# A change to a kernel

A Trainium2 kernel in raw Bass. Each change is traced through the code before it is run; then its result is given, and at the end why.

## The inputs

From the reference program:

~~~python
kernel_name = 'mk_xattn_ffn_d1_seqx_r8_256f14'
~~~

The reference program's inputs, by name, type and shape:

~~~text
x: float32 [8, 128, 256]
ctx_2048: float32 [8, 128, 256]
mask_BxS2_bk0: bool [8, 128]
L0_ffn_wa: float32 [256, 16]
L0_ffn_rg: float32 [16, 256, 128]
L0_ffn_rgb: float32 [16, 128]
L0_ffn_rw1: float32 [16, 256, 128]
L0_ffn_rb1: float32 [16, 128]
L0_ffn_rw2: float32 [16, 128, 256]
L0_ffn_rb2: float32 [16, 256]
L0_ffn_sg: float32 [2, 256, 128]
L0_ffn_sgb: float32 [2, 128]
L0_ffn_sw1: float32 [2, 256, 128]
L0_ffn_sb1: float32 [2, 128]
L0_ffn_sw2: float32 [2, 128, 256]
L0_ffn_sb2: float32 [2, 256]
~~~

## The kernel

This version passes the check below. Lines that stand in the diff are not repeated here, as marked.

~~~python
from contextlib import ExitStack
import concourse.bass as bass
from concourse import mybir
# ... lines 4 to 9 stand in the diff
EPS = 1e-5
NEG = -1e30
def xattn_moe(nc, x, ctx_mem, mask, wa, rg, rgb, rw1, rb1, rw2, rb2, sg, sgb, sw1, sb1, sw2, sb2, out):
    T, S, D = x.shape
    E, _, F = rg.shape
    SH = sg.shape[0]
    EA = E + SH
    KC = D // P
# ... lines 18 to 26 stand in the diff
        def sb(name, shape, dt=F32):
            return stack.enter_context(nc.sbuf_tensor(name, shape, dt))
        def sem(name):
            return stack.enter_context(nc.semaphore(name))
        bank = [stack.enter_context(nc.psum_tensor(f"bank{i}", [P, 512], F32)) for i in range(8)]
        ident = sb("ident", [P, P])
        power = sb("power", [P, T])
        ones_row = sb("ones_row", [1, P])
        expert_no = sb("expert_no", [P, T, E])
        xs = sb("xs", [P, T, D])
        mem = sb("mem", [P, T, D])
        mask_row = sb("mask_row", [1, T * P], U8)
        wa_sb = sb("wa_sb", [P, KC, E])
        bias_rows = sb("bias_rows", [2 * EA, F])
        b2_rows = sb("b2_rows", [EA, D])
        shut_row = sb("shut_row", [1, T * P])
        any_row = sb("any_row", [1, T])
        any_open = sb("any_open", [P, T])
        stats = sb("stats", [P, T, 6])
        mean_var = sb("mean_var", [P, T, 2])
        var_eps = sb("var_eps", [P, T])
        rstd = sb("rstd", [P, T])
        xn = sb("xn", [P, T, D])
        xm_t = sb("xm_t", [P, T, 4, P])
        row_max = sb("row_max", [P, T])
        neg_max = sb("neg_max", [P, T])
        probs = sb("probs", [P, T, P])
        prob_sum = sb("prob_sum", [P, T])
        prob_inv = sb("prob_inv", [P, T])
        prob_scale = sb("prob_scale", [P, T])
        probs_t = sb("probs_t", [P, T, P])
        acc = sb("acc", [P, T, D])
        stats2 = sb("stats2", [P, T, 6])
        mean_var2 = sb("mean_var2", [P, T, 2])
        var_eps2 = sb("var_eps2", [P, T])
        rstd2 = sb("rstd2", [P, T])
        hn = sb("hn", [P, T, D])
        hn_t = sb("hn_t", [P, KC, T * P])
        logits = sb("logits", [P, T, E])
        hit = sb("hit", [P, T, E])
        place = sb("place", [P, T, E])
        best = sb("best", [P, 2, T])
        best_no = sb("best_no", [P, 2, T])
        chosen = sb("chosen", [P, 2, T, E])
        rest = sb("rest", [P, T, E])
        exp_neg = sb("exp_neg", [P, 2, T])
        one_plus = sb("one_plus", [P, 2, T])
        gate_sum = sb("gate_sum", [P, T])
        gate_inv = sb("gate_inv", [P, T])
        share = sb("share", [P, 2, T])
        part = sb("part", [P, 2, T, E])
# ... lines 78 to 87 stand in the diff
        consts = sem("consts")
        power_made = sem("power_made")
        eps_made = sem("eps_made")
        eps2_made = sem("eps2_made")
        x_in = [sem("x_in0"), sem("x_in1")]
        mem_in = [sem("mem_in0"), sem("mem_in1")]
        mask_in = sem("mask_in")
        small_in = sem("small_in")
        w_in = [sem("w_in0"), sem("w_in1")]
        out_done = sem("out_done")
        shut_made = sem("shut_made")
        any_summed = sem("any_summed")
        any_made = sem("any_made")
        stat_made = sem("stat_made")
        aggr_made = sem("aggr_made")
        rstd_made = sem("rstd_made")
        xn_made = sem("xn_made")
        xm_turned = sem("xm_turned")
        xm_copied = sem("xm_copied")
        scores_made = sem("scores_made")
        max_made = sem("max_made")
        neg_made = sem("neg_made")
        probs_made = sem("probs_made")
        probs_turned = sem("probs_turned")
        probs_copied = sem("probs_copied")
        inv_made = sem("inv_made")
        scale_made = sem("scale_made")
        read_made = sem("read_made")
        h_made = sem("h_made")
        stat2_made = sem("stat2_made")
        aggr2_made = sem("aggr2_made")
        rstd2_made = sem("rstd2_made")
        hn_made = sem("hn_made")
        hn_turned = sem("hn_turned")
        hn_copied = sem("hn_copied")
        logits_made = sem("logits_made")
        route = sem("route")
        gate_exp = sem("gate_exp")
        combine_made = sem("combine_made")
        combine_turned = sem("combine_turned")
        combine_copied = sem("combine_copied")
        bias_turned = sem("bias_turned")
        bias_copied = sem("bias_copied")
# ... lines 131 to 137 stand in the diff
        y_made = sem("y_made")
        down_made = sem("down_made")
        down_added = sem("down_added")
        block = stack.enter_context(nc.Block())
        @block.sync
        def _(sp):
            for g, (a, b) in enumerate(((0, FIRST), (FIRST, T))):
                sp.dma_start(xs[:, a:b, :], x[a:b].rearrange("t p d -> p t d")).then_inc(x_in[g], 16)
                sp.dma_start(mem[:, a:b, :], ctx_mem[a:b].rearrange("t p d -> p t d")).then_inc(mem_in[g], 16)
                if g == 0:
                    sp.dma_start(mask_row[:, :], mask.rearrange("(o t) m -> o (t m)", o=1)).then_inc(mask_in, 16)
            sp.dma_start(wa_sb[:, :, :], wa.rearrange("(c p) e -> p c e", p=P)).then_inc(small_in, 16)
            for row, src in ((0, rgb), (E, sgb), (EA, rb1), (EA + E, sb1)):
                sp.dma_start(bias_rows[row:row + src.shape[0], :], src).then_inc(small_in, 16)
            sp.dma_start(b2_rows[0:E, :], rb2).then_inc(small_in, 16)
            sp.dma_start(b2_rows[E:EA, :], sb2).then_inc(small_in, 16)
            def load_expert(j, g, w1, w2):
                sp.dma_start(wg[:, j, :, :], g.rearrange("o (c p) f -> p (o c) f", p=P)).then_inc(w_in[j], 16)
                sp.dma_start(wu[:, j, :, :], w1.rearrange("o (c p) f -> p (o c) f", p=P)).then_inc(w_in[j], 16)
# ... lines 157 to 172 stand in the diff
                               pattern=[[-1, P]], channel_multiplier=1).then_inc(consts, 1)
            pool.memset(ones_row[:, :], 1.0).then_inc(consts, 1)
# ... lines 175 to 180 stand in the diff
                pool.wait_ge(mv_sem, b)
                pool.tensor_scalar(ve[:, a:b], mv[:, a:b, 1], EPS, None, ALU.add).then_inc(ve_sem, 1)
                pool.wait_ge(ve_sem, 1 if a == 0 else 2)
                pool.tensor_tensor(rs[:, a:b], ve[:, a:b], power[:, a:b], ALU.pow).then_inc(rs_sem, 1)
            for a, b in ((0, FIRST), (FIRST, T)):
                inverse_deviation(mean_var, var_eps, rstd, aggr_made, eps_made, rstd_made, a, b)
            inverse_deviation(mean_var2, var_eps2, rstd2, aggr2_made, eps2_made, rstd2_made, 0, T)
# ... lines 188 to 196 stand in the diff
                if t == 0:
                    pe.wait_ge(mem_in[0], 16)
                if t == FIRST:
                    pe.wait_ge(mem_in[1], 16)
                if t >= 2:
                    pe.wait_ge(xm_copied, t - 1)
                for c in range(KC):
                    pe.transpose(bank[t % 2][:, (KC + c) * P:(KC + c + 1) * P], mem[:, t, c * P:(c + 1) * P],
                                 ident[:, :])
                pe.wait_ge(xn_made, t + 1)
                for c in range(KC):
                    mm = pe.transpose(bank[t % 2][:, c * P:(c + 1) * P], xn[:, t, c * P:(c + 1) * P], ident[:, :])
                mm.then_inc(xm_turned, 1)
            for t in range(T):
                pe.wait_ge(xm_copied, t + 1)
                if t >= 2:
                    pe.wait_ge(probs_made, t - 1)
                for c in range(KC):
                    pe.matmul(bank[2 + t % 2][:, 0:P], xm_t[:, t, c, :], xm_t[:, t, KC + c, :],
                              start=(c == 0), stop=False)
                pe.matmul(bank[2 + t % 2][:, 0:P], ones_row[:, :], shut_row[:, t * P:(t + 1) * P],
                          start=False, stop=True).then_inc(scores_made, 1)
            for t in range(T):
                pe.wait_ge(probs_made, t + 1)
                if t >= 2:
                    pe.wait_ge(probs_copied, t - 1)
                pe.transpose(bank[4 + t % 2][:, 0:P], probs[:, t, :], ident[:, :]).then_inc(probs_turned, 1)
            pe.wait_ge(any_made, 1)
            for t in range(T):
                pe.wait_ge(probs_copied, t + 1)
                if t >= 2:
                    pe.wait_ge(h_made, t - 1)
                pe.matmul(bank[6 + t % 2][:, 0:D], probs_t[:, t, :], mem[:, t, :],
                          start=True, stop=True).then_inc(read_made, 1)
            pe.wait_ge(small_in, 7 * 16)
            pe.transpose(bank[4][:, 0:2 * EA], bias_rows[:, :], ident[0:2 * EA, 0:2 * EA]).then_inc(bias_turned, 1)
            for t in range(T):
                pe.wait_ge(hn_made, t + 1)
                if t >= 2:
                    pe.wait_ge(hn_copied, t - 1)
                for c in range(KC):
                    mm = pe.transpose(bank[t % 2][:, c * P:(c + 1) * P], hn[:, t, c * P:(c + 1) * P], ident[:, :])
                mm.then_inc(hn_turned, 1)
            for t in range(T):
                pe.wait_ge(hn_copied, t + 1)
                for c in range(KC):
# ... lines 243 to 293 stand in the diff
        @block.scalar
        def _(act):
            def copy_inputs(t, j):
                act.wait_ge(xm_turned, t + 1)
                act.copy(xm_t[:, t, :, :], bank[j][:, :]).then_inc(xm_copied, 1)
            each_tile(copy_inputs)
            def exp_scores(t, j):
                act.wait_ge(neg_made, t + 1)
                act.activation(probs[:, t, :], bank[2 + j][:, 0:P], ACT.Exp,
                               bias=neg_max[:, t:t + 1], scale=SCALE,
                               accum_out=prob_sum[:, t:t + 1]).then_inc(probs_made, 1)
            each_tile(exp_scores)
            def copy_probs(t, j):
                act.wait_ge(probs_turned, t + 1)
                act.copy(probs_t[:, t, :], bank[4 + j][:, 0:P]).then_inc(probs_copied, 1)
            each_tile(copy_probs)
            act.wait_ge(bias_turned, 1)
            act.copy(bias_t[:, :], bank[4][:, 0:2 * EA]).then_inc(bias_copied, 1)
            def copy_hn(t, j):
                act.wait_ge(hn_turned, t + 1)
                act.copy(hn_t[:, :, t * P:(t + 1) * P],
                         bank[j][:, 0:D].rearrange("p (c s) -> p c s", c=KC)).then_inc(hn_copied, 1)
            each_tile(copy_hn)
            act.wait_ge(route, ROUTE_BEST)
            act.activation(exp_neg[:, :, :], best[:, :, :], ACT.Exp, scale=-1.0).then_inc(gate_exp, 1)
# ... lines 319 to 340 stand in the diff
            dve.tensor_scalar(shut_row[:, :], mask_row[:, :], -NEG / SCALE, NEG / SCALE,
                              ALU.mult, ALU.add).then_inc(shut_made, 1)
            dve.tensor_reduce(any_row[:, :], mask_row[:, :].rearrange("o (t m) -> o t m", t=T), AX.X,
                              ALU.max).then_inc(shut_made, 1)
            def layernorm(src, st, mv, rs, dst, st_sem, mv_sem, rs_sem, dst_sem, a, b, before=None):
                def moments(t, j):
                    if before is not None:
                        before(t, j)
                    dve.bn_stats(st[:, t, :], src[:, t, :]).then_inc(st_sem, 1)
                    dve.wait_ge(st_sem, t + 1)
                    dve.bn_aggr(mv[:, t, :], st[:, t, :]).then_inc(mv_sem, 1)
                each_tile(moments, a, b)
                dve.wait_ge(rs_sem, 1 if a == 0 else 2)
                def normalise(t, j):
                    dve.tensor_scalar(dst[:, t, :], src[:, t, :],
                                      mv[:, t, 0:1], rs[:, t:t + 1],
                                      ALU.subtract, ALU.mult).then_inc(dst_sem, 1)
                each_tile(normalise, a, b)
            for g, (a, b) in enumerate(((0, FIRST), (FIRST, T))):
                dve.wait_ge(x_in[g], 16)
                layernorm(xs, stats, mean_var, rstd, xn, stat_made, aggr_made, rstd_made, xn_made, a, b)
            dve.wait_ge(any_summed, 1)
            dve.tensor_copy(any_open[:, :], bank[7][:, 0:T]).then_inc(any_made, 1)
            def maxima(t, j):
                dve.wait_ge(scores_made, t + 1)
                dve.tensor_reduce(row_max[:, t:t + 1], bank[2 + j][:, 0:P], AX.X, ALU.max).then_inc(max_made, 1)
                dve.wait_ge(max_made, t + 1)
                dve.tensor_scalar(neg_max[:, t:t + 1], row_max[:, t:t + 1], -SCALE, None,
                                  ALU.mult).then_inc(neg_made, 1)
            each_tile(maxima)
            dve.wait_ge(probs_made, T)
            dve.reciprocal(prob_inv[:, :], prob_sum[:, :]).then_inc(inv_made, 1)
            dve.wait_ge(inv_made, 1)
            dve.wait_ge(any_made, 1)
            dve.tensor_tensor(prob_scale[:, :], prob_inv[:, :], any_open[:, :], ALU.mult).then_inc(scale_made, 1)
            dve.wait_ge(scale_made, 1)
            def add_readout(t, j):
                dve.wait_ge(read_made, t + 1)
                dve.scalar_tensor_tensor(out=acc[:, t, :], in0=bank[6 + j][:, 0:D],
                                         scalar=prob_scale[:, t:t + 1], in1=xs[:, t, :],
                                         op0=ALU.mult, op1=ALU.add).then_inc(h_made, 1)
                dve.wait_ge(h_made, t + 1)
            layernorm(acc, stats2, mean_var2, rstd2, hn, stat2_made, aggr2_made, rstd2_made, hn_made, 0, T,
                      before=add_readout)
            step = [0]
            def routed(ins):
                step[0] += 1
# ... lines 388 to 394 stand in the diff
            for k in range(2):
                src = logits if k == 0 else rest
                routed(dve.tensor_reduce(best[:, k, :], src[:, :, :], AX.X, ALU.max))
                dve.wait_ge(route, step[0])
                routed(dve.tensor_tensor(hit[:, :, :], src[:, :, :], over_experts(best[:, k, :]), ALU.is_lt))
                dve.wait_ge(route, step[0])
                routed(dve.scalar_tensor_tensor(out=place[:, :, :], in0=hit[:, :, :], scalar=float(E),
                                                in1=expert_no[:, :, :], op0=ALU.mult, op1=ALU.add))
                dve.wait_ge(route, step[0])
                routed(dve.tensor_reduce(best_no[:, k, :], place[:, :, :], AX.X, ALU.min))
                dve.wait_ge(route, step[0])
                routed(dve.tensor_tensor(chosen[:, k, :, :], expert_no[:, :, :], over_experts(best_no[:, k, :]),
                                         ALU.is_equal))
                dve.wait_ge(route, step[0])
                if k == 0:
                    routed(dve.scalar_tensor_tensor(out=rest[:, :, :], in0=chosen[:, 0, :, :], scalar=-3e38,
# ... lines 411 to 416 stand in the diff
            routed(dve.reciprocal(exp_neg[:, :, :], one_plus[:, :, :]))
            dve.wait_ge(route, step[0])
            routed(dve.tensor_tensor(gate_sum[:, :], exp_neg[:, 0, :], exp_neg[:, 1, :], ALU.add))
            dve.wait_ge(route, step[0])
            routed(dve.reciprocal(gate_inv[:, :], gate_sum[:, :]))
            dve.wait_ge(route, step[0])
            for k in range(2):
                routed(dve.tensor_tensor(share[:, k, :], exp_neg[:, k, :], gate_inv[:, :], ALU.mult))
            dve.wait_ge(route, step[0])
            for k in range(2):
                routed(dve.tensor_tensor(part[:, k, :, :], chosen[:, k, :, :], over_experts(share[:, k, :]),
                                         ALU.mult))
            dve.wait_ge(route, step[0])
            dve.tensor_tensor(combine[:, :, 0:E], part[:, 0, :, :], part[:, 1, :, :],
# ... lines 431 to 465 stand in the diff
_OUTS = [((8, 128, 256), "float32")]
def kernel(**inputs):
    import numpy as _np
    import concourse.bacc as _bacc
    from concourse import mybir as _mybir
    from concourse.bass_utils import run_bass_kernel_spmd as _run
    nc = _bacc.Bacc("TRN2", target_bir_lowering=False, num_devices=1)
    arrays, args = {}, []
    for name in _INS:
        a = _np.ascontiguousarray(inputs[name])
        arrays[f"in_{name}_dram"] = a
        args.append(nc.dram_tensor(f"in_{name}_dram", a.shape, _mybir.dt.from_np(a.dtype), kind="ExternalInput").ap())
    for i, (shape, dtype) in enumerate(_OUTS):
        dt = _mybir.dt.from_np(_np.dtype(dtype))
        args.append(nc.dram_tensor(f"out_{i}_dram", shape, dt, kind="ExternalOutput").ap())
    xattn_moe(nc, *args)
    r = _run(nc, [arrays], core_ids=[0])
    got = tuple(r.results[0][f"out_{i}_dram"] for i in range(len(_OUTS)))
    return got[0]
~~~

## The check

Each version is built for the chip and then run in the instruction-level simulator with its race detector on. The run must end, and the outputs must be finite and agree with the reference within bounds. A version can fail by a data race, a semaphore race, a deadlock, NaN or inf, wrong values, a read of memory that it has not written, or a refusal by the build. The simulator fills memory that was never written with NaN and refuses most reads of bytes that still belong to an earlier tile.

## Change 1, to the kernel above

~~~diff
--- before.py
+++ after.py
@@ -4,6 +4,9 @@
 P = 128
 F32 = mybir.dt.float32
 U8 = mybir.dt.uint8
+I32 = mybir.dt.int32
+U32 = mybir.dt.uint32
+BF16 = mybir.dt.bfloat16
 ALU = mybir.AluOpType
 ACT = mybir.ActivationFunctionType
 AX = mybir.AxisListType
@@ -18,9 +21,17 @@
     HALF = T * P // 2
     SCALE = float(D) ** -0.5
     FIRST = 2
+    K = 2
+    SLOT_READ = 5
+    CONSTS = 10
+    ROUTED_LOADS = 5 * E // 4 + 2
     ROUTE_BEST = 12
-    def col_of(e):
-        return E + e if isinstance(e, int) else e - SH
+    NT = K * T + E - 1
+    RING = 4
+    LAST_LAG = 3
+    PEELED = 7
+    TURNS = (NT - PEELED) // RING
+    assert NT == PEELED + RING * TURNS
     assert S == P and F == P and D == 2 * P and SH == 2 and E % 2 == 0
     stack = ExitStack()
     with stack:
@@ -78,10 +89,40 @@
         combine = sb("combine", [P, T, EA])
         combine_t = sb("combine_t", [EA, T * P])
         bias_t = sb("bias_t", [P, 2 * EA])
-        bias_now = sb("bias_now", [P, 2])
-        wg = sb("wg", [P, 2, KC, F])
-        wu = sb("wu", [P, 2, KC, F])
-        wd = sb("wd", [P, 2, D])
+        wg = sb("wg", [P, SH, KC, F])
+        wu = sb("wu", [P, SH, KC, F])
+        wd = sb("wd", [P, SH, D])
+        before = sb("before", [P, P])
+        ones = sb("ones", [P, P])
+        fill_mark = sb("fill_mark", [P, E, T])
+        lower = sb("lower", [P, E, E])
+        tile_no = sb("tile_no", [1, NT, E])
+        taken = sb("taken", [P, T, E])
+        fills = sb("fills", [P, E, T])
+        tiles = sb("tiles", [P, E])
+        tiles_before = sb("tiles_before", [P, E, E])
+        base = sb("base", [P, E])
+        end = sb("end", [1, E])
+        past = sb("past", [1, NT, E])
+        tile_expert_f = sb("tile_expert_f", [1, NT])
+        tile_expert = sb("tile_expert", [1, NT], I32)
+        slot_of = sb("slot_of", [P, T, E])
+        slot_part = sb("slot_part", [P, K, T, E])
+        slot = sb("slot", [P, K, T], U32)
+        zeros = sb("zeros", [P, D])
+        w_gu = sb("w_gu", [P, KC, E, 2 * F])
+        w_d = sb("w_d", [P, E, D])
+        bias_gu = sb("bias_gu", [P, E, 2 * F])
+        slots_in = sb("slots_in", [P, RING, D])
+        slots_t = sb("slots_t", [P, 2, KC, P])
+        biased = sb("biased", [P, 2, 2 * F])
+        r_gated = sb("r_gated", [P, 2, F])
+        r_y = sb("r_y", [P, 2, F])
+        r_yt = sb("r_yt", [P, 2, P])
+        r_out = sb("r_out", [P, RING, D])
+        picked = xm_t[:, :, :, :].rearrange("p t (k c) s -> p k t (c s)", k=K)
+        slots_dram = nc.dram_tensor("slots_dram", [NT * P, D], F32).ap()
+        expert_out_dram = nc.dram_tensor("expert_out_dram", [NT * P, D], F32).ap()
         gated = sb("gated", [P, 2, HALF])
         y_t = sb("y_t", [P, 2, HALF])
         ident_made = sem("ident_made")
@@ -131,7 +172,29 @@
         hn_added = sem("hn_added")
         b2_made = sem("b2_made")
         b2_added = sem("b2_added")
-        bias_picked = sem("bias_picked")
+        zeros_made = sem("zeros_made")
+        slots_cleared = sem("slots_cleared")
+        routed_in = sem("routed_in")
+        taken_made = sem("taken_made")
+        ranks_made = sem("ranks_made")
+        slot_step = sem("slot_step")
+        slot_made = sem("slot_made")
+        tile_expert_made = sem("tile_expert_made")
+        slots_sent = sem("slots_sent")
+        slots_read = [sem(f"slots_read{j}") for j in range(RING)]
+        slots_turned = sem("slots_turned")
+        slots_copied = sem("slots_copied")
+        r_up_made = sem("r_up_made")
+        r_biased = sem("r_biased")
+        r_gelu_made = sem("r_gelu_made")
+        r_y_made = sem("r_y_made")
+        r_y_turned = sem("r_y_turned")
+        r_y_copied = sem("r_y_copied")
+        r_down_made = sem("r_down_made")
+        r_out_copied = sem("r_out_copied")
+        r_out_sent = [sem(f"r_out_sent{j}") for j in range(RING)]
+        picked_in = [sem(f"picked_in{i}") for i in range(K * T)]
+        picked_added = sem("picked_added")
         gate_made = sem("gate_made")
         up_made = sem("up_made")
         gelu_made = sem("gelu_made")
@@ -157,16 +220,50 @@
                 sp.dma_start(wd[:, j, :], w2.rearrange("o f d -> f (o d)")).then_inc(w_in[j], 16)
             for j in range(SH):
                 load_expert(j, sg[j:j + 1], sw1[j:j + 1], sw2[j:j + 1])
-            with sp.Fori(0, E // 2) as n:
-                for j in range(2):
-                    sp.wait_ge(down_made, 8 * n + 4 * (j + 1))
-                    e = bass.ds(2 * n + j, 1)
-                    load_expert(j, rg[e], rw1[e], rw2[e])
-            sp.wait_ge(down_added, 8 * EA)
-            sp.dma_start(out.rearrange("t p d -> p t d"), acc[:, :, :]).then_inc(out_done, 16)
-            sp.wait_ge(out_done, 16)
+            sp.wait_ge(zeros_made, 1)
+            sp.dma_start(slots_dram.rearrange("(i p) d -> p i d", p=P),
+                         zeros[:, :].rearrange("p (o d) -> p o d", o=1).broadcast_to([P, NT, D])).then_inc(slots_cleared, 16)
+            for e in range(0, E, 4):
+                for c in range(KC):
+                    sp.dma_start(w_gu[:, c, e:e + 4, 0:F],
+                                 rg[e:e + 4, c * P:(c + 1) * P, :].rearrange("e p f -> p e f")).then_inc(routed_in, 16)
+                    sp.dma_start(w_gu[:, c, e:e + 4, F:2 * F],
+                                 rw1[e:e + 4, c * P:(c + 1) * P, :].rearrange("e p f -> p e f")).then_inc(routed_in, 16)
+                sp.dma_start(w_d[:, e:e + 4, :], rw2[e:e + 4].rearrange("e f d -> f e d")).then_inc(routed_in, 16)
+            for half, src in enumerate((rgb, rb1)):
+                sp.dma_start(bias_gu[:, :, half * F:(half + 1) * F],
+                             src.rearrange("(o e) f -> o e f", o=1).broadcast_to([P, E, F])).then_inc(routed_in, 16)
+            def read_slots(n, c):
+                t = RING * n + c
+                sp.dma_start(slots_in[:, c % RING, :],
+                             slots_dram[bass.ds(t * P, P), :]).then_inc(slots_read[c % RING], 16)
+            def send_out(n, c):
+                t = RING * n + c
+                sp.wait_ge(r_out_copied, t + 1)
+                sp.dma_start(expert_out_dram[bass.ds(t * P, P), :],
+                             r_out[:, c % RING, :]).then_inc(r_out_sent[c % RING], 16)
+            def step(n, c):
+                sp.wait_ge(slots_turned, RING * n + c + 1)
+                read_slots(n, c + RING)
+                send_out(n, c - LAST_LAG)
+            sp.wait_ge(slots_sent, 16 * K * T)
+            for c in range(RING):
+                read_slots(0, c)
+            for c in range(LAST_LAG):
+                sp.wait_ge(slots_turned, c + 1)
+                read_slots(0, c + RING)
+            with sp.Fori(0, (NT - PEELED) // RING) as n:
+                for c in range(LAST_LAG, LAST_LAG + RING):
+                    step(n, c)
+            for c in range(NT - PEELED, NT):
+                send_out(0, c)
+            for t in range(T):
+                sp.wait_ge(picked_added, K * (t + 1))
+                sp.dma_start(out[t], acc[:, t, :]).then_inc(out_done, 16)
+            sp.wait_ge(out_done, 16 * T)
         @block.gpsimd
         def _(pool):
+            pool.memset(zeros[:, :], 0.0).then_inc(zeros_made, 1)
             pool.memset(ident[:, :], 0.0).then_inc(ident_made, 1)
             pool.wait_ge(ident_made, 1)
             pool.affine_select(out=ident[:, :], in_=ident[:, :], compare_op=ALU.not_equal, fill=1.0, base=0,
@@ -175,6 +272,18 @@
             pool.iota(expert_no[:, :, :], pattern=[[0, T], [1, E]], base=0, channel_multiplier=0,
                       allow_small_or_imprecise_dtypes=True).then_inc(consts, 1)
             pool.memset(combine[:, :, E:EA], 1.0).then_inc(consts, 1)
+            pool.memset(ones[:, :], 1.0).then_inc(consts, 1)
+            pool.wait_ge(consts, 5)
+            pool.affine_select(out=before[:, :], in_=ones[:, :], compare_op=ALU.is_gt, fill=0.0, base=0,
+                               pattern=[[1, P]], channel_multiplier=-1).then_inc(consts, 1)
+            pool.iota(fill_mark[:, :, :], pattern=[[0, E], [P, T]], base=0, channel_multiplier=0,
+                      allow_small_or_imprecise_dtypes=True).then_inc(consts, 1)
+            pool.memset(lower[:, :, :], 1.0).then_inc(consts, 1)
+            pool.iota(tile_no[:, :, :], pattern=[[1, NT], [0, E]], base=0, channel_multiplier=0,
+                      allow_small_or_imprecise_dtypes=True).then_inc(consts, 1)
+            pool.wait_ge(consts, 9)
+            pool.affine_select(out=lower[:, :, :], in_=lower[:, :, :], compare_op=ALU.is_gt, fill=0.0, base=0,
+                               pattern=[[1, E], [-1, E]], channel_multiplier=0).then_inc(consts, 1)
             pool.memset(power[:, :], -0.5).then_inc(power_made, 1)
             pool.wait_ge(power_made, 1)
             def inverse_deviation(mv, ve, rs, mv_sem, ve_sem, rs_sem, a, b):
@@ -188,9 +297,24 @@
             for t in range(T):
                 pool.wait_ge(hn_made, t + 1)
                 pool.tensor_tensor(acc[:, t, :], acc[:, t, :], hn[:, t, :], ALU.add).then_inc(hn_added, 1)
+            pool.wait_ge(slots_cleared, 16)
+            pool.wait_ge(slot_made, 1)
+            for t in range(T):
+                for k in range(K):
+                    pool.indirect_dma_start(
+                        out=slots_dram[:, :], out_offset=bass.IndirectOffsetOnAxis(ap=slot[:, k, t:t + 1], axis=0),
+                        in_=hn[:, t, :], in_offset=None).then_inc(slots_sent, 16)
+            for j in range(RING):
+                pool.wait_ge(r_out_sent[j], 16 * len(range(j, NT, RING)))
+            for t in range(T):
+                for k in range(K):
+                    pool.indirect_dma_start(
+                        out=picked[:, k, t, :], out_offset=None, in_=expert_out_dram[:, :],
+                        in_offset=bass.IndirectOffsetOnAxis(ap=slot[:, k, t:t + 1], axis=0)
+                    ).then_inc(picked_in[K * t + k], 16)
         @block.tensor
         def _(pe):
-            pe.wait_ge(consts, 4)
+            pe.wait_ge(consts, CONSTS)
             pe.wait_ge(shut_made, 2)
             pe.matmul(bank[7][:, 0:T], ones_row[:, :], any_row[:, :], start=True, stop=True).then_inc(any_summed, 1)
             for t in range(T):
@@ -243,51 +367,126 @@
                     mm = pe.matmul(bank[2][:, t * E:(t + 1) * E], hn_t[:, c, t * P:(t + 1) * P], wa_sb[:, c, :],
                                    start=(c == 0), stop=(c == KC - 1))
             mm.then_inc(logits_made, 1)
-            pe.wait_ge(combine_made, 2)
-            pe.wait_ge(bias_copied, 1)
-            for t in range(T):
-                mm = pe.transpose(bank[4 + t // 4][0:EA, (t % 4) * P:(t % 4 + 1) * P], combine[:, t, :], ident[:, :])
-            mm.then_inc(combine_turned, 1)
-            pe.wait_ge(combine_copied, 2)
-            for t in range(T):
-                if t >= 4:
-                    pe.wait_ge(b2_added, t - 3)
-                pe.matmul(bank[4 + t % 4][:, 0:D], combine_t[:, t * P:(t + 1) * P], b2_rows[:, :],
-                          start=True, stop=True).then_inc(b2_made, 1)
-            def expert(n, j, first):
-                e = 2 * n + j
-                pe.wait_ge(w_in[j], 48 * (n + 1))
-                for h in range(2):
-                    if not first:
-                        pe.wait_ge(gelu_made, 2 * (e - 1) + h + 1)
-                    for c in range(KC):
-                        mm = pe.matmul(bank[h][:, :], wg[:, j, c, :], hn_t[:, c, h * HALF:(h + 1) * HALF],
-                                       start=(c == 0), stop=(c == KC - 1))
-                    mm.then_inc(gate_made, 1)
-                    if not first:
-                        pe.wait_ge(y_made, 2 * (e - 1) + h + 1)
-                    for c in range(KC):
-                        mm = pe.matmul(bank[2 + h][:, :], wu[:, j, c, :], hn_t[:, c, h * HALF:(h + 1) * HALF],
-                                       start=(c == 0), stop=(c == KC - 1))
-                    mm.then_inc(up_made, 1)
+            def combine_biases():
+                pe.wait_ge(combine_made, 2)
+                for t in range(T):
+                    mm = pe.transpose(bank[4 + t // 4][0:EA, (t % 4) * P:(t % 4 + 1) * P], combine[:, t, :],
+                                      ident[:, :])
+                mm.then_inc(combine_turned, 1)
+                pe.wait_ge(combine_copied, 2)
+                for t in range(T):
+                    if t >= 4:
+                        pe.wait_ge(b2_added, t - 3)
+                    pe.matmul(bank[4 + t % 4][:, 0:D], combine_t[:, t * P:(t + 1) * P], b2_rows[:, :],
+                              start=True, stop=True).then_inc(b2_made, 1)
+            def ranks():
+                pe.wait_ge(taken_made, 1)
+                pe.matmul(bank[7][:, 0:T * E], before[:, :], taken[:, :, :], start=True, stop=False,
+                          skip_group_check=True)
+                for t in range(T):
+                    mm = pe.matmul(bank[7][:, (t + 1) * E:(T + 1) * E], ones[:, :],
+                                   taken[:, t:t + 1, :].broadcast_to([P, T - t, E]),
+                                   start=False, stop=(t == T - 1), skip_group_check=True)
+                mm.then_inc(ranks_made, 1)
+            def shared_up(e, h):
+                if e:
+                    pe.wait_ge(gelu_made, 2 * (e - 1) + h + 1)
+                for c in range(KC):
+                    mm = pe.matmul(bank[h][:, :], wg[:, e, c, :], hn_t[:, c, h * HALF:(h + 1) * HALF],
+                                   start=(c == 0), stop=(c == KC - 1))
+                mm.then_inc(gate_made, 1)
+                if e:
+                    pe.wait_ge(y_made, 2 * (e - 1) + h + 1)
+                for c in range(KC):
+                    mm = pe.matmul(bank[2 + h][:, :], wu[:, e, c, :], hn_t[:, c, h * HALF:(h + 1) * HALF],
+                                   start=(c == 0), stop=(c == KC - 1))
+                mm.then_inc(up_made, 1)
+            def shared_down(e):
                 for t in range(T):
                     q, r = t // (T // 2), t % (T // 2)
                     if r == 0:
                         pe.wait_ge(y_made, 2 * e + q + 1)
                     if t % 2 == 0:
-                        if first:
+                        if e == 0:
                             pe.wait_ge(b2_added, T)
                         else:
                             pe.wait_ge(down_added, 8 * (e - 1) + t + 2)
                     mm = pe.matmul(bank[4 + t // 2][:, (t % 2) * D:(t % 2 + 1) * D],
-                                   y_t[:, q, r * P:(r + 1) * P], wd[:, j, :], start=True, stop=True)
+                                   y_t[:, q, r * P:(r + 1) * P], wd[:, e, :], start=True, stop=True)
                     if t % 2:
                         mm.then_inc(down_made, 1)
-            for j in range(SH):
-                expert(0, j, j == 0)
-            with pe.Fori(1, EA // 2) as n:
-                for j in range(2):
-                    expert(n, j, False)
+            pe.wait_ge(w_in[0], 48)
+            shared_up(0, 0)
+            ranks()
+            shared_up(0, 1)
+            pe.wait_ge(bias_copied, 1)
+            pe.wait_ge(slot_step, SLOT_READ)
+            combine_biases()
+            shared_down(0)
+            pe.wait_ge(w_in[1], 48)
+            shared_up(1, 0)
+            shared_up(1, 1)
+            shared_down(1)
+            def turn_slots(n, c):
+                t = RING * n + c
+                pe.wait_ge(slots_read[c % RING], 16 * (n + c // RING + 1))
+                if isinstance(t, int) and t < 2:
+                    pe.wait_ge(gelu_made, 2 * SH)
+                else:
+                    pe.wait_ge(slots_copied, t - 1)
+                for k in range(KC):
+                    mm = pe.transpose(bank[c % 2][:, k * P:(k + 1) * P], slots_in[:, c % RING, k * P:(k + 1) * P],
+                                      ident[:, :])
+                mm.then_inc(slots_turned, 1)
+            def routed_up(n, c, e):
+                t = RING * n + c
+                pe.wait_ge(slots_copied, t + 1)
+                if isinstance(t, int) and t < 2:
+                    pe.wait_ge(y_made, 2 * SH)
+                else:
+                    pe.wait_ge(r_biased, t - 1)
+                for k in range(KC):
+                    mm = pe.matmul(bank[2 + c % 2][:, 0:2 * F], slots_t[:, c % 2, k, :],
+                                   w_gu[:, k, bass.ds(e, 1), :], start=(k == 0), stop=(k == KC - 1))
+                mm.then_inc(r_up_made, 1)
+            def routed_down(n, c, e):
+                t = RING * n + c
+                pe.wait_ge(r_y_copied, t + 1)
+                if isinstance(t, int) and t < 2:
+                    pe.wait_ge(down_added, T * SH)
+                else:
+                    pe.wait_ge(r_out_copied, t - 1)
+                pe.matmul(bank[6 + c % 2][:, 0:D], r_yt[:, c % 2, :], w_d[:, bass.ds(e, 1), :],
+                          start=True, stop=True).then_inc(r_down_made, 1)
+            def turn_y(n, c):
+                t = RING * n + c
+                pe.wait_ge(r_y_made, t + 1)
+                if isinstance(t, int) and t < 2:
+                    pe.wait_ge(down_added, T * SH)
+                else:
+                    pe.wait_ge(r_y_copied, t - 1)
+                pe.transpose(bank[4 + c % 2][:, 0:P], r_y[:, c % 2, :], ident[:, :]).then_inc(r_y_turned, 1)
+            def expert_of(n, c):
+                return pe.value_load(tile_expert[0:1, bass.ds(RING * n + c, 1)], min_val=0, max_val=E - 1)
+            def step(n, c):
+                s = c if isinstance(n, int) else None
+                if s is None or s < NT:
+                    turn_slots(n, c)
+                if s is None or 1 <= s < NT + 1:
+                    routed_up(n, c - 1, expert_of(n, c - 1))
+                if s is None or s >= LAST_LAG:
+                    routed_down(n, c - LAST_LAG, expert_of(n, c - LAST_LAG))
+                if s is None or 2 <= s < NT + 2:
+                    turn_y(n, c - 2)
+            pe.wait_ge(tile_expert_made, 1)
+            pe.wait_ge(routed_in, 16 * ROUTED_LOADS)
+            for c in range(PEELED):
+                step(0, c)
+            with pe.Fori(0, TURNS) as n:
+                for c in range(PEELED, PEELED + RING):
+                    step(n, c)
+            for c in range(NT, NT + LAST_LAG):
+                step(0, c)
         def each_tile(step, first=0, last=T):
             for t in range(first, last):
                 step(t, t % 2)
@@ -319,22 +518,46 @@
             act.wait_ge(combine_turned, 1)
             for q in range(2):
                 act.copy(combine_t[:, q * HALF:(q + 1) * HALF], bank[4 + q][0:EA, :]).then_inc(combine_copied, 1)
-            def expert(n, j, first):
-                e = 2 * n + j
-                act.wait_ge(gelu_made, 2 * e)
-                act.copy(bias_now[:, j:j + 1], bias_t[:, bass.ds(col_of(e), 1)]).then_inc(bias_picked, 1)
+            for e in range(SH):
                 for h in range(2):
-                    act.wait_ge(bias_picked, e + 1)
                     act.wait_ge(gate_made, 2 * e + h + 1)
-                    if not first:
+                    if e:
                         act.wait_ge(y_made, 2 * (e - 1) + h + 1)
                     act.activation(gated[:, h, :], bank[h][:, :], ACT.Gelu,
-                                   bias=bias_now[:, j:j + 1]).then_inc(gelu_made, 1)
-            for j in range(SH):
-                expert(0, j, j == 0)
-            with act.Fori(1, EA // 2) as n:
-                for j in range(2):
-                    expert(n, j, False)
+                                   bias=bias_t[:, E + e:E + e + 1]).then_inc(gelu_made, 1)
+            def copy_slots(n, c):
+                t = RING * n + c
+                act.wait_ge(slots_turned, t + 1)
+                if not isinstance(t, int) or t >= 2:
+                    act.wait_ge(r_up_made, t - 1)
+                act.copy(slots_t[:, c % 2, :, :], bank[c % 2][:, 0:D]).then_inc(slots_copied, 1)
+            def routed_gelu(n, c):
+                t = RING * n + c
+                act.wait_ge(r_biased, t + 1)
+                if not isinstance(t, int) or t >= 2:
+                    act.wait_ge(r_y_made, t - 1)
+                act.activation(r_gated[:, c % 2, :], biased[:, c % 2, 0:F], ACT.Gelu).then_inc(r_gelu_made, 1)
+            def copy_out(n, c):
+                t = RING * n + c
+                act.wait_ge(r_down_made, t + 1)
+                if not isinstance(t, int) or t >= RING:
+                    act.wait_ge(r_out_sent[c % RING], 16 * (n + c // RING))
+                act.copy(r_out[:, c % RING, :], bank[6 + c % 2][:, 0:D]).then_inc(r_out_copied, 1)
+            def step(n, c):
+                s = c if isinstance(n, int) else None
+                if s is None or s < NT:
+                    copy_slots(n, c)
+                if s is None or 1 <= s < NT + 1:
+                    routed_gelu(n, c - 1)
+                if s is None or s >= LAST_LAG:
+                    copy_out(n, c - LAST_LAG)
+            for c in range(PEELED):
+                step(0, c)
+            with act.Fori(0, TURNS) as n:
+                for c in range(PEELED, PEELED + RING):
+                    step(n, c)
+            for c in range(NT, NT + LAST_LAG):
+                step(0, c)
         @block.vector
         def _(dve):
             dve.wait_ge(mask_in, 16)
@@ -388,7 +611,7 @@
                 ins.then_inc(route, 1)
             def over_experts(v):
                 return v.rearrange("p (t o) -> p t o", o=1).broadcast_to([P, T, E])
-            dve.wait_ge(consts, 4)
+            dve.wait_ge(consts, CONSTS)
             dve.wait_ge(logits_made, 1)
             routed(dve.tensor_copy(logits[:, :, :], bank[2][:, 0:T * E]))
             dve.wait_ge(route, 1)
@@ -411,6 +634,8 @@
                                                     in1=logits[:, :, :], op0=ALU.mult, op1=ALU.add))
                     dve.wait_ge(route, step[0])
             assert step[0] == ROUTE_BEST
+            dve.wait_ge(consts, CONSTS)
+            dve.tensor_tensor(taken[:, :, :], chosen[:, 0, :, :], chosen[:, 1, :, :], ALU.add).then_inc(taken_made, 1)
             dve.wait_ge(gate_exp, 1)
             routed(dve.tensor_scalar(one_plus[:, :, :], exp_neg[:, :, :], 1.0, None, ALU.add))
             dve.wait_ge(route, step[0])
@@ -431,35 +656,102 @@
                               ALU.add).then_inc(combine_made, 1)
             dve.wait_ge(combine_made, 1)
             dve.sem_inc(combine_made, 1)
+            done = [0]
+            def slotted(ins):
+                done[0] += 1
+                ins.then_inc(slot_step, 1)
+                dve.wait_ge(slot_step, done[0])
+            dve.wait_ge(ranks_made, 1)
+            counts = bank[7][:, T * E:(T + 1) * E]
+            slotted(dve.tensor_tensor(fills[:, :, :], counts.rearrange("p (e o) -> p e o", o=1).broadcast_to([P, E, T]),
+                                      fill_mark[:, :, :], ALU.is_gt))
+            slotted(dve.tensor_reduce(tiles[:, :], fills[:, :, :], AX.X, ALU.add))
+            slotted(dve.tensor_tensor(tiles_before[:, :, :], lower[:, :, :],
+                                      tiles[:, :].rearrange("p (o f) -> p o f", o=1).broadcast_to([P, E, E]), ALU.mult))
+            slotted(dve.tensor_reduce(base[:, :], tiles_before[:, :, :], AX.X, ALU.add))
+            slotted(dve.scalar_tensor_tensor(out=slot_of[:, :, :],
+                                             in0=base[:, :].rearrange("p (o e) -> p o e", o=1).broadcast_to([P, T, E]),
+                                             scalar=float(P), in1=bank[7][:, 0:T * E].rearrange("p (t e) -> p t e", t=T),
+                                             op0=ALU.mult, op1=ALU.add))
+            assert done[0] == SLOT_READ
+            for k in range(K):
+                slotted(dve.tensor_tensor(slot_part[:, k, :, :], chosen[:, k, :, :], slot_of[:, :, :], ALU.mult))
+            dve.tensor_reduce(slot[:, :, :], slot_part[:, :, :, :], AX.X, ALU.add).then_inc(slot_made, 1)
+            slotted(dve.tensor_tensor(end[:, :], base[0:1, :], tiles[0:1, :], ALU.add))
+            slotted(dve.tensor_tensor(past[:, :, :], end[:, :].rearrange("p (o e) -> p o e", o=1).broadcast_to([1, NT, E]),
+                                      tile_no[:, :, :], ALU.is_le))
+            slotted(dve.tensor_reduce(tile_expert_f[:, :], past[:, :, :], AX.X, ALU.add))
+            dve.tensor_scalar(tile_expert[:, :], tile_expert_f[:, :], float(E - 1), None,
+                              ALU.min).then_inc(tile_expert_made, 1)
             for t in range(T):
                 dve.wait_ge(b2_made, t + 1)
                 dve.wait_ge(hn_added, t + 1)
                 dve.tensor_tensor(acc[:, t, :], bank[4 + t % 4][:, 0:D], acc[:, t, :], ALU.add).then_inc(b2_added, 1)
-            def expert(n, j, first):
-                e = 2 * n + j
+            for e in range(SH):
                 for h in range(2):
                     dve.wait_ge(up_made, 2 * e + h + 1)
                     dve.wait_ge(gelu_made, 2 * e + h + 1)
-                    if not first:
+                    if e:
                         dve.wait_ge(down_made, 4 * (e - 1) + 2 * h + 2)
                     dve.scalar_tensor_tensor(out=y_t[:, h, :], in0=bank[2 + h][:, :],
-                                             scalar=bias_t[:, bass.ds(EA + col_of(e), 1)], in1=gated[:, h, :],
+                                             scalar=bias_t[:, EA + E + e:EA + E + e + 1], in1=gated[:, h, :],
                                              op0=ALU.add, op1=ALU.mult).then_inc(y_made, 1)
                 for t in range(T):
                     if t % 2 == 0:
                         dve.wait_ge(down_made, 4 * e + t // 2 + 1)
-                    if first:
+                    if e == 0:
                         dve.wait_ge(b2_added, t + 1)
                     else:
                         dve.wait_ge(down_added, 8 * (e - 1) + t + 1)
-                    dve.scalar_tensor_tensor(out=acc[:, t, :], in0=bank[4 + t // 2][:, (t % 2) * D:(t % 2 + 1) * D],
-                                             scalar=combine[:, t, bass.ds(col_of(e), 1)], in1=acc[:, t, :],
-                                             op0=ALU.mult, op1=ALU.add).then_inc(down_added, 1)
-            for j in range(SH):
-                expert(0, j, j == 0)
-            with dve.Fori(1, EA // 2) as n:
-                for j in range(2):
-                    expert(n, j, False)
+                    dve.tensor_tensor(acc[:, t, :], bank[4 + t // 2][:, (t % 2) * D:(t % 2 + 1) * D], acc[:, t, :],
+                                      ALU.add).then_inc(down_added, 1)
+            def add_bias(n, c, e):
+                t = RING * n + c
+                dve.wait_ge(r_up_made, t + 1)
+                if not isinstance(t, int) or t >= 2:
+                    dve.wait_ge(r_y_made, t - 1)
+                dve.tensor_tensor(biased[:, c % 2, :], bank[2 + c % 2][:, 0:2 * F],
+                                  bias_gu[:, bass.ds(e, 1), :].rearrange("p o f -> p (o f)"), ALU.add).then_inc(r_biased, 1)
+            def multiply(n, c):
+                t = RING * n + c
+                dve.wait_ge(r_biased, t + 1)
+                dve.wait_ge(r_gelu_made, t + 1)
+                if not isinstance(t, int) or t >= 2:
+                    dve.wait_ge(r_y_turned, t - 1)
+                dve.tensor_tensor(r_y[:, c % 2, :], r_gated[:, c % 2, :], biased[:, c % 2, F:2 * F],
+                                  ALU.mult).then_inc(r_y_made, 1)
+            def copy_y(n, c):
+                t = RING * n + c
+                dve.wait_ge(r_y_turned, t + 1)
+                if not isinstance(t, int) or t >= 2:
+                    dve.wait_ge(r_down_made, t - 1)
+                dve.tensor_copy(r_yt[:, c % 2, :], bank[4 + c % 2][:, 0:P]).then_inc(r_y_copied, 1)
+            def step(n, c):
+                s = c if isinstance(n, int) else None
+                if s is None or 1 <= s < NT + 1:
+                    e = dve.value_load(tile_expert[0:1, bass.ds(RING * n + c - 1, 1)], min_val=0, max_val=E - 1)
+                    add_bias(n, c - 1, e)
+                    multiply(n, c - 1)
+                if s is None or 2 <= s < NT + 2:
+                    copy_y(n, c - 2)
+            dve.wait_ge(tile_expert_made, 1)
+            dve.wait_ge(routed_in, 16 * ROUTED_LOADS)
+            for c in range(PEELED):
+                step(0, c)
+            with dve.Fori(0, TURNS) as n:
+                for c in range(PEELED, PEELED + RING):
+                    step(n, c)
+            for c in range(NT, NT + LAST_LAG):
+                step(0, c)
+            for t in range(T):
+                for k in range(K):
+                    dve.wait_ge(picked_in[K * t + k], 16)
+                    if k == 0:
+                        dve.wait_ge(down_added, T * (SH - 1) + t + 1)
+                    else:
+                        dve.wait_ge(picked_added, K * t + k)
+                    dve.scalar_tensor_tensor(out=acc[:, t, :], in0=picked[:, k, t, :], scalar=share[:, k, t:t + 1],
+                                             in1=acc[:, t, :], op0=ALU.mult, op1=ALU.add).then_inc(picked_added, 1)
 _INS = ["x", "ctx_2048", "mask_BxS2_bk0", "L0_ffn_wa", "L0_ffn_rg", "L0_ffn_rgb", "L0_ffn_rw1", "L0_ffn_rb1",
         "L0_ffn_rw2", "L0_ffn_rb2", "L0_ffn_sg", "L0_ffn_sgb", "L0_ffn_sw1", "L0_ffn_sb1", "L0_ffn_sw2",
         "L0_ffn_sb2"]
~~~

### Trace

1. The hunks, in diff order.
 - Dtypes I32, U32, BF16 added.
 - Constants: K=2, SLOT_READ=5, CONSTS=10, NT=K*T+E-1, RING=4, PEELED=7, TURNS; `col_of` removed.
 - Buffers: `bias_now` removed; `wg/wu/wd` sized by SH; routing buffers, whole routed weights, ring buffers, `picked` as a view of `xm_t`, and two DRAM scratch tensors added.
 - Semaphores: `bias_picked` replaced by about thirty names.
 - SP: the expert loop is replaced by a scratch clear, routed loads, slot reads, output sends and per-t output.
 - Pool: `zeros`, more constants, indirect scatter and gather.
 - PE: the wait on `combine_made` moves into `combine_biases`; `ranks` added (bank 7); the order around `shared_up` changes (banks 0 to 3); a routed pipeline follows.
 - ACT: shared gelu with static bias, plus routed copies and gelu.
 - DVE: `taken`, slot arithmetic, static shared loop, routed steps, final weighted adds.

2. Constants. T=8 from the output shape. The `consts` increments are: ident 1, ones_row 2, expert_no 3, combine 4, ones 5, before 6, fill_mark 7, lower 8, tile_no 9, lower's select 10. The waits at 5 and 9 precede the reads of `ones` and `lower`. CONSTS=10 matches the count.

3. Loop counts. NT=15+E, and the assert asks NT=7+4*TURNS. SP reads tiles 0..3, then 4..6, then on trip n 4n+7..4n+10. The last trip, n=TURNS-1, ends at 4*TURNS+6=NT-1. Sends cover 4n..4n+3, up to NT-8, and the tail sends NT-7..NT-1. Every tile is read and sent once.

4. Does a ring slot get overwritten while in use? `read_slots(n, c + RING)` follows `sp.wait_ge(slots_turned, RING * n + c + 1)`, so tile 4 enters slot 0 only after tile 0 was transposed. PE waits `16 * (n + c // RING + 1)`: tile 7 on slot 3 wants 32, its second read. Only one DMA per slot semaphore is in flight at once. For `r_out`, `copy_out` of tile 4 waits `r_out_sent[0]` at 16. Both rings close.

5. Ranks. `before` keeps ones where j-p>0, so the product gives a count of earlier rows. The first matmul has start=True over columns 0..8E-1 of bank 7; the second kind covers `(t+1)*E` to 9E, with T-t blocks. Columns 8E..9E-1 are not touched by the first matmul. Is this a stale accumulate? The Trainium skill's PSUM page says `first_mm` clears the bits of the whole 2 KiB bank on the written quadrants, so t=0 overwrites those columns and the later t add. The counts come out right.

6. Bank 7 lifetime. The DVE slot steps read bank 7 up to step 5, `slot_of`. `combine_biases` writes banks 4 to 7 after `pe.wait_ge(slot_step, SLOT_READ)`. The earlier readout from bank 7 was consumed on DVE before `taken_made`, on which `ranks` waits. This bank is ordered on both sides.

7. The removed wait. Formerly, after `mm.then_inc(logits_made, 1)`, PE ran `pe.wait_ge(combine_made, 2)` before any expert matmul. `combine_made` is raised on DVE after the whole routing, hence after the copy of the logits. The new order after the logits matmuls is:
 `pe.wait_ge(w_in[0], 48)`, `shared_up(0, 0)`, `ranks()`, `shared_up(0, 1)`.
 With e=0 both `if e:` waits in `shared_up` are skipped. So h=0 writes bank[0] and then `pe.matmul(bank[2 + h][:, :], wu[:, e, c, :], ...)`, that is, all 512 columns of bank 2.

8. Who used those banks last?
 - Bank 0: ACT's `copy_hn` reads it, and PE waited `hn_copied` up to T before the logits matmuls, so it closes.
 - Bank 2: the logits matmuls wrote `bank[2][:, t * E:(t + 1) * E]`, and DVE reads them with `routed(dve.tensor_copy(logits[:, :, :], bank[2][:, 0:T * E]))` after `logits_made`.

 Does anything make PE wait for that copy? `w_in[0]` is raised by three SP loads of shared expert 0, which SP issues with no printed wait on routing; it can stand at 48 long before. The first PE wait that implies the copy is `taken_made` in `ranks()`, which comes after `shared_up(0, 0)`. The lines from the logits matmul to the first `shared_up` call are all printed in the hunk, and no other wait stands there.

9. By hand: PE finishes the logits and raises `logits_made`=1; its queue goes on with two gate matmuls into bank 0 and the first up matmul into bank 2 with start=True. DVE meanwhile passes `dve.wait_ge(logits_made, 1)` and reads columns 0..8E-1 of bank 2. The gate matmuls only give time; they order nothing. The PSUM page of the Trainium skill says that hardware does not arbitrate two engines on one bank and quadrant, and that semaphores must guard it. The read and the write are on the same bytes, so this is an unordered access pair on every schedule, whether or not the bytes actually change first.

10. Bank 3 in `shared_up(0, 1)`: the scores were last read by ACT's exp, and PE waited `probs_made` to T; `ranks` also precedes it. It closes.

11. Other places, briefly.
 - `slots_dram` is cleared before the scatter by `slots_cleared`, and read after `slots_sent` 16*K*T. The gather waits for all `r_out_sent` totals.
 - `picked` overlays `xm_t`, whose PE reads ended before the scores.
 - PE step order: `routed_down(c-3)` needs `r_y_copied` c-2, fed by `turn_y` one step earlier, so no cycle appears.
 - `ranks` needs only `taken_made`, which DVE raises before waiting `ranks_made`, so there is no deadlock.
 - GpSimd touches no PSUM in the new code.
 - The `slot` reduce writes 4-byte U32 in SBUF; the printed lines show no refusal for it.

12. Weighing. The only fault found is bank 2: the first up matmul of shared expert 0 against DVE's logits copy, freed by moving the `combine_made` wait. It is met before any routed tile runs and depends on no data. Wrong logits could follow from it, but the race detector should report the pair first. The forecast is a data race on PSUM bank 2.

Verdict before the run: it fails with a data race (chance of passing: 5 in 100).

### Result

The version was refused by the build.

~~~text
ValueError: Not accumulating in float32! This might be a precision bug. Fix or silence `with nc.allow_low_precision(reason=...):`
  line 773, in kernel: xattn_moe(nc, *args)
  line 561, in xattn_moe: @block.vector
  line 679, in _: dve.tensor_reduce(slot[:, :, :], slot_part[:, :, :, :], AX.X, ALU.add).then_inc(slot_made, 1)
~~~

## Trying a fix

The message refuses an ALU.add reduction whose result is not float32, at the line that reduces `slot_part` into `slot`. Change 1 declares `slot_part` float32 by default and `slot` as U32, because the indirect DMAs take integer row numbers; step 11 saw only the 4-byte width. The other added sums, into `tiles`, `base` and `tile_expert_f`, are float32, and `tile_expert` is converted by a separate non-reducing instruction. A repair must supply that same split: reduce into a float32 buffer, wait, convert into `slot`, and raise `slot_made` only on the conversion. Silencing the check would not mend it. The refusal also hid the race of steps 7 to 9. It is closed here by making PE wait for `route` at 1, the logits copy's own increment, before `shared_up(0, 0)`.

~~~diff
--- before.py
+++ after.py
@@ -109,4 +109,5 @@
         slot_of = sb("slot_of", [P, T, E])
         slot_part = sb("slot_part", [P, K, T, E])
+        slot_f = sb("slot_f", [P, K, T])
         slot = sb("slot", [P, K, T], U32)
         zeros = sb("zeros", [P, D])
@@ -416,4 +417,5 @@
                     if t % 2:
                         mm.then_inc(down_made, 1)
+            pe.wait_ge(route, 1)
             pe.wait_ge(w_in[0], 48)
             shared_up(0, 0)
@@ -677,5 +679,6 @@
             for k in range(K):
                 slotted(dve.tensor_tensor(slot_part[:, k, :, :], chosen[:, k, :, :], slot_of[:, :, :], ALU.mult))
-            dve.tensor_reduce(slot[:, :, :], slot_part[:, :, :, :], AX.X, ALU.add).then_inc(slot_made, 1)
+            slotted(dve.tensor_reduce(slot_f[:, :, :], slot_part[:, :, :, :], AX.X, ALU.add))
+            dve.tensor_copy(slot[:, :, :], slot_f[:, :, :]).then_inc(slot_made, 1)
             slotted(dve.tensor_tensor(end[:, :], base[0:1, :], tiles[0:1, :], ALU.add))
             slotted(dve.tensor_tensor(past[:, :, :], end[:, :].rearrange("p (o e) -> p o e", o=1).broadcast_to([1, NT, E]),
~~~

The sum is now float32, and `slotted` orders it before the conversion. Slot numbers are integers far below 2^24, so the conversion is exact. `slot_f` costs 64 bytes per partition; the extra `slot_step` count comes after SLOT_READ. DVE's first `route` increment needs only `logits_made` and `consts`, so PE's wait makes no cycle, and later increments follow that one. The remaining risk is the DVE code after the refused line, which has not been built, and the untried pipeline. Chance of passing: 80 in 100.

The patched version passed the check.

The patched version passed; it was not run on a chip. The patch cures the refusal, as the sum is now float32. "The refusal also hid the race" is proven by no run: the two mends were never tested apart. "A repair must supply that same split" and "Silencing the check would not mend it" are too strong: the message itself offers `nc.allow_low_precision` as a way past the refusal, and no run tried it. Placed before `shared_up(0, 0)`, the `route` wait also holds the bank 0 gate matmuls; holding the up matmuls would suffice.

## Why change 1 failed

The deciding rule is the builder's: an add reduction must accumulate in float32, unless `nc.allow_low_precision` silences the check. The error is raised while the vector block is being traced, before any program exists. Before change 1 no printed add reduction had an integer output; `slot` is new.

Step 11's test of width and memory could not settle this. A legal place for 4-byte words says nothing of the dtype in which the sum is accumulated. The patched version makes the sum in float32 and uses no `allow_low_precision`, so the check is met, not silenced. The row numbers lie below NT * P; the VectorE page of the Trainium skill gives 2^24 as the bound under which its fp32 arithmetic is exact for integers.

For bank 2 the protection before the change was `pe.wait_ge(combine_made, 2)`, which stood ahead of every expert matmul.

On a chip. The build refuses this version, so no program exists and nothing reaches a chip.

The trace in hindsight. Step 11 wrongly passed the `slot` reduction on "the printed lines show no refusal for it": the rule is the builder's and stands in no line of the kernel. The check counts "a refusal by the build" among the failures, and the declaration of `slot` stands in the buffer hunk. Setting down the output dtype of each new `ALU.add` reduction singles out this one as the only integer output. Step 1 also miscounts the new semaphores: the hunk prints 23 names, which stand for 44 semaphores. In step 11, the PE reads of `xm_t` did not end "before the scores": they are the score matmuls themselves, which end long before the gather into `picked`.

The bank 2 finding of steps 7 to 9 agrees with the printed order: `shared_up(0, 0)` writes all of bank 2 before `ranks()` waits for `taken_made`. No run of the failing version shows it, and the patched version orders the pair by `route`. Step 12 named that race as the only fault and forecast it, but a build refusal comes before any run.

Step 6 speaks of "the earlier readout from bank 7" as consumed before `taken_made`; that holds, through `hn` and the logits.

To carry over. When a change adds add reductions, check the output dtype of each one against the builder's float32 accumulation check, above all where the result is an integer index. A possible race in the same change ranks after such a refusal.
